# A change to a kernel

A Trainium2 kernel in raw Bass. Each change is traced through the code before it is run; then its result is given, and at the end why.

## The inputs

From the reference program:

~~~python
kernel_name = 'mk_pixart_resid_d1_seqx_r4_2f8f26'
~~~

The reference program's inputs, by name, type and shape:

~~~text
x: float32 [2, 1024, 256]
ctx_1024: float32 [2, 154, 256]
condB_tau: float32 [2]
fside_BxS2_0: float32 [2, 154]
L0_xcond_Wq: float32 [256, 256]
L0_xcond_bq: float32 [256]
L0_xcond_Wk: float32 [256, 256]
L0_xcond_bk: float32 [256]
L0_xcond_Wv: float32 [256, 256]
L0_xcond_bv: float32 [256]
L0_xcond_Wo: float32 [256, 256]
L0_xcond_bo: float32 [256]
L0_ffn_router_w: float32 [256, 8]
L0_ffn_router_b: float32 [8]
L0_ffn_w1: float32 [8, 256, 2048]
L0_ffn_b1: float32 [8, 2048]
L0_ffn_w2: float32 [8, 1024, 256]
L0_ffn_b2: float32 [8, 256]
~~~

## The kernel

This version passes the check below. Parts that the changes do not touch are left out, as marked.

~~~python
from contextlib import ExitStack
import numpy as np
import concourse.bass as bass
from concourse import mybir
ALU = mybir.AluOpType
ACT = mybir.ActivationFunctionType
AX_X = mybir.AxisListType.X
F32 = mybir.dt.float32
BF16 = mybir.dt.bfloat16
I32 = mybir.dt.int32
U32 = mybir.dt.uint32
P = 128
BATCH, SEQ, DIM = 2, 1024, 256
HEADS, HDIM = 16, 16
CTX = 154
CTX_PAD = 160
HEAD_ROWS = 128
REST = CTX - HEAD_ROWS
EXPERTS, HIDDEN = 8, 1024
EPS = 1e-5
SCALE = HDIM ** -0.5
TOKENS = BATCH * SEQ
TILES = TOKENS // P
CHUNK = 512
CHUNKS = TOKENS // CHUNK
CHUNKS_LAST = CHUNKS - 1
TPC = CHUNK // P
KD = DIM // P
GROUPS = HEADS // 4
SLOT_TILES = TOKENS // P + EXPERTS - 1
QUARTERS = 4
HQ = HIDDEN // QUARTERS
KH = HQ // P
HIDDEN_BLOCKS = 2 * KH
BANK = 512
Q_PARTS = (0, 0, 1, 1, 0, 2)
K_PARTS = (0, 1, 0, 1, 2, 0)
SPLIT = len(Q_PARTS) * HDIM
STACK = SPLIT + 3
STACK_T = STACK + 3
HEADS_PER_BANK = BANK // CTX
SCORE_BANKS = -(-HEADS // HEADS_PER_BANK)
UNITS_PER_GROUP = 5
UNITS = GROUPS * UNITS_PER_GROUP
EXPERT_W = KD * 2 * HQ + KH * DIM
EARLY_EXPERTS = 2
MAX_AT = 0
UNIT_AT = 5
OUT_PERIOD = 4
TURN_O, NORMALISE, TURN_ON, COPY_ON, PROJECT, RESIDUAL, NORM2, TURN_X2, COPY_X2, ROUTE, LOGITS = 2, 3, 4, 5, 5, 6, 8, 10, 11, 12, 13
Q_AT = {2: (-1, 17), 3: (0, 18)}
PROBS = 6
WARM_UPS = 20
GATHERS = 4
RING = 3
ROUND_AT = 1.5 * 2.0 ** 30
MAX_TILES = TOKENS // P
ARGMAX_AT = {0: (CHUNKS_LAST, 2), 1: (CHUNKS_LAST, 6)}
RANK_AT = {0: (CHUNKS_LAST, 3), 1: (CHUNKS_LAST, 7)}
PLACE_AT = {0: (CHUNKS_LAST, 4), 1: (CHUNKS_LAST, 8)}
def constants():
    p = np.arange(P)
    parts = {
        "ident": np.eye(P),
        "upper": (p[:, None] < p[None, :]) * 1.0,
        "minus_lane": np.tile(-p, (P, 1)),
        "first_expert": np.tile(EXPERTS - np.arange(EXPERTS), (P, 1)),
        "room_rounded": np.tile(ROUND_AT + P * p, (P, 1)),
        "token_number": P * np.arange(TILES)[None, :] + p[:, None] + 1,
        "slot_start": np.tile(P * np.arange(SLOT_TILES), (P, 1)),
        "room_start": np.tile(TOKENS * np.arange(EXPERTS), (P, 1)),
        "of_expert": (p[:, None] // MAX_TILES == np.arange(EXPERTS)[None, :]) * 1.0,
        "within_room": P * (p % MAX_TILES)[:, None],
        "one8": np.ones((P, EXPERTS)),
        "spare_row": 1 + TOKENS + np.stack([np.tile(p[:, None], (1, SLOT_TILES)),
                                            P * np.arange(SLOT_TILES)[None, :] + p[:, None]], axis=1).reshape(P, -1),
        "rest_rows": ((p[:, None] // 32 == np.arange(4)[None, :]) & (p[:, None] % 32 < REST)) * 1.0,
    }
    at, spans = 0, {}
    for name, a in parts.items():
        spans[name] = (at, at + a.shape[1])
        at += a.shape[1]
    return np.concatenate([np.asarray(a, np.float32) for a in parts.values()], axis=1), spans
CONSTANTS, SPANS = constants()
def build(nc, x, ctx_t, tau, delta, wq, bq, wk, bk, wv, bv, wo, bo, rw, rb, weights, b1, b2, const, ones, minus_ones, out,
          q_parts, k_parts, d_parts, rows):
    ctx = ExitStack()
    early = ExitStack()
    with ctx:
        def sb(name, shape, dt=F32, stack=ctx):
            return stack.enter_context(nc.sbuf_tensor(name, shape, dt))
        def bank(name):
            return ctx.enter_context(nc.psum_tensor(name, [P, BANK], F32))
        def sem(name):
            return ctx.enter_context(nc.semaphore(name))
        consts = sb("consts", [P, CONSTANTS.shape[1]])
        slot_row = sb("slot_row", [P, 2, SLOT_TILES], U32)
        tile_expert = sb("tile_expert", [1, SLOT_TILES], I32)
        def const_of(name):
            return consts[:, SPANS[name][0]:SPANS[name][1]]
        ident = const_of("ident")
        ident_b = sb("ident_b", [P, P], BF16)[:, :]
        b1_sb = sb("b1_sb", [P, QUARTERS * EXPERTS, HIDDEN_BLOCKS])
        sb("first_experts", [P, EARLY_EXPERTS * EXPERT_W], stack=early)
        q_stack = sb("q_stack", [P, 3, HEADS, CHUNK], BF16, early)
        xn = sb("xn", [P, 2, TPC, DIM], stack=early)
        xn_t = sb("xn_t", [P, KD, CHUNK], stack=early)
        q_split = sb("q_split", [P, KD, 3, CHUNK], BF16, early)
        q_rest = sb("q_rest", [P, KD, CHUNK], stack=early)
        k_stack = sb("k_stack", [P, BATCH, HEADS, CTX_PAD], BF16, early)
        wq_sb = sb("wq_sb", [P, KD, DIM], stack=early)
        wk_sb = sb("wk_sb", [P, KD, DIM], stack=early)
        wv_sb = sb("wv_sb", [P, KD, DIM], stack=early)
        row_max = sb("row_max", [P, 2, TPC, HEADS], stack=early)
        max_rest = sb("max_rest", [P, TPC, HEADS], stack=early)
        max_split = sb("max_split", [P, TPC, 3, HEADS], BF16, early)
        max_t = sb("max_t", [P, 2, CHUNK], BF16, early)
        v_main = sb("v_main", [P, BATCH, HEADS, 32], stack=early)
        v_rest = sb("v_rest", [P, BATCH, GROUPS, 4, 32], stack=early)
        probs = sb("probs", [P, PROBS, CHUNK], stack=early)
        x_sb = sb("x_sb", [P, TILES, DIM], stack=early)
        attn_t = sb("attn_t", [P, 2, GROUPS, CHUNK], stack=early)
        inverse = sb("inverse", [P, TPC, HEADS], stack=early)
        attn = sb("attn", [P, TPC, DIM], stack=early)
        attn_nt = sb("attn_nt", [P, TPC, KD, P], stack=early)
        row_buf = sb("row_buf", [P, TPC, 2 * DIM], stack=early)
        x2n_t = sb("x2n_t", [P, TPC, KD, P], stack=early)
        bo_sb = sb("bo_sb", [P, DIM], stack=early)
        wo_sb = sb("wo_sb", [P, KD, DIM], stack=early)
        rw_sb = sb("rw_sb", [P, KD, EXPERTS], stack=early)
        rb_sb = sb("rb_sb", [P, EXPERTS], stack=early)
        bq_sb = sb("bq_sb", [P, KD], stack=early)
        bk_sb = sb("bk_sb", [P, KD], stack=early)
        bv_sb = sb("bv_sb", [P, DIM], stack=early)
        tau_sb = sb("tau_sb", [P, BATCH], stack=early)
        stats1 = sb("stats1", [P, TILES, 6], stack=early)
        mv1 = sb("mv1", [P, TILES, 2], stack=early)
        var1 = sb("var1", [P, TILES], stack=early)
        rstd1 = sb("rstd1", [P, TILES], stack=early)
        stats2 = sb("stats2", [P, TILES, 6], stack=early)
        mv2 = sb("mv2", [P, TILES, 2], stack=early)
        var2 = sb("var2", [P, TILES], stack=early)
        rstd2 = sb("rstd2", [P, TILES], stack=early)
        warm = sb("warm", [P, CHUNK], BF16, early)
        minus_half = sb("minus_half", [P, TPC], stack=early)
        logits = sb("logits", [P, TILES, EXPERTS], stack=early)
        upper_b = sb("upper_b", [P, P], BF16, early)
        ones_b = sb("ones_b", [P, P], BF16, early)
        setup = early.enter_context(ExitStack())
        v_tmp = sb("v_tmp", [P, BATCH, 2, DIM], stack=setup)
        ctx_sb = sb("ctx_sb", [P, KD, BATCH, CTX_PAD], stack=setup)
        k_full = sb("k_full", [P, BATCH, KD, CTX_PAD], stack=setup)
        k_rest = sb("k_rest", [P, BATCH, KD, CTX_PAD], stack=setup)
        k_split = sb("k_split", [P, BATCH, KD, 3, CTX_PAD], BF16, setup)
        delta_sb = sb("delta_sb", [BATCH, CTX], stack=setup)
        delta_rest = sb("delta_rest", [BATCH, CTX], stack=setup)
        delta_split = sb("delta_split", [BATCH, 3, CTX], BF16, setup)
        setup.close()
        best = sb("best", [P, TILES], stack=early)
        key = sb("key", [P, TPC, EXPERTS], stack=early)
        onehot_b = sb("onehot_b", [P, TILES, EXPERTS], BF16, early)
        before = sb("before", [P, CHUNKS, EXPERTS], BF16, early)
        chunk_count = sb("chunk_count", [P, EXPERTS], stack=early)
        place = sb("place", [P, TPC, EXPERTS], stack=early)
        slot = sb("slot", [P, TILES], stack=early)
        room = sb("room", [P, TILES], stack=early)
        slot_lane = sb("slot_lane", [P, TILES], stack=early)
        room_hot = sb("room_hot", [P, TILES, P], stack=early)
        token_at = sb("token_at", [P, TILES, P], stack=early)
        first_tokens = sb("first_tokens", [P, P], stack=early)
        room_tokens = sb("room_tokens", [P, P], stack=early)
        rounded = sb("rounded", [P, EXPERTS], stack=early)
        last_slot = sb("last_slot", [P, EXPERTS], stack=early)
        span_of = sb("span_of", [P, 2, EXPERTS], stack=early)
        room_span = sb("room_span", [P, 2], stack=early)
        room_slot = sb("room_slot", [P, 1], stack=early)
        room_used = sb("room_used", [P, 1], stack=early)
        room_to_slot = sb("room_to_slot", [P, SLOT_TILES], stack=early)
        unused = sb("unused", [P, SLOT_TILES], stack=early)
        spare = sb("spare", [P, 2, SLOT_TILES], stack=early)
        ended = sb("ended", [1, SLOT_TILES, EXPERTS], stack=early)
        expert_f = sb("expert_f", [1, SLOT_TILES], stack=early)
        early.close()
        w_sb = sb("w_sb", [P, 2 * EXPERTS, EXPERT_W])
        b2_sb = sb("b2_sb", [P, EXPERTS, DIM])
        slot_in = sb("slot_in", [P, GATHERS, 2 * DIM])
        w1_now = sb("w1_now", [P, RING, KD, 2 * HQ])
        hidden = sb("hidden", [P, RING, HIDDEN_BLOCKS, P])
        gate = sb("gate", [P, RING, KH, P])
        act_ut = sb("act_ut", [P, RING, KH, P])
        y_acc = sb("y_acc", [P, SLOT_TILES, DIM])
        slot_xt = sb("slot_xt", [P, SLOT_TILES, KD, P])
        banks = [bank(f"bank{n}") for n in range(8)]
        score_ps, st_ps, o_ps, work_ps = banks[0:2], banks[2:4], banks[4:6], banks[6:8]
        h_ps, y_ps, xin_ps = banks[0:3], banks[3:6], banks[6:8]
        s_consts = sem("s_consts")
        s_x = [sem(f"s_x{c}") for c in range(CHUNKS)]
        s_q_weights = sem("s_q_weights")
# ... lines 199 to 243 left out
        score_ready = sem("score_ready")
        max_done = sem("max_done")
        max_parts = sem("max_parts")
        mt_ready = sem("mt_ready")
# ... lines 248 to 258 left out
        logits_ready = sem("logits_ready")
        logits_done = sem("logits_done")
        onehot_done = sem("onehot_done")
        before_done = sem("before_done")
        rank_ready = sem("rank_ready")
        rank_read = sem("rank_read")
        hots_done = sem("hots_done")
        first_ready = sem("first_ready")
# ... lines 267 to 282 left out
        def stack_slot(c):
            return (c + 2) % 3
        def route_due(c, i, table):
            return [chunk for chunk, at in table.items() if (c, i) == at]
        def out_ps(t):
            n = t % TPC if t >= TILES - TPC else 0
            return (work_ps, score_ps, st_ps, o_ps)[n]
        def slot_used(sem_of, engine, n, j):
            if j < RING:
                back = j + SLOT_TILES - max(i for i in range(SLOT_TILES) if i % RING == j)
            else:
                back = RING
            if not isinstance(n, int) or n >= back:
                engine.wait_ge(sem_of, n - back + 1)
        STEPS = SCORE_BANKS * TPC
        SCHEDULE = [(c, i) for c in range(-1, CHUNKS) for i in range(STEPS)] + [(CHUNKS, 0), (CHUNKS, 1)]
        def due(c, i, step):
            chunk, n = divmod(STEPS * (c - 1) + i - step, STEPS)
            return [TPC * chunk + n // OUT_PERIOD] if 0 <= chunk < CHUNKS - 1 and n in range(0, TPC * OUT_PERIOD, OUT_PERIOD) else []
        def score_bank(c, i):
            return (score_ps + st_ps)[i % 4] if c == 0 else score_ps[i % 2]
        def unit_due(c, i, lag):
            chunk, unit = divmod(STEPS * c + i - UNIT_AT - lag, STEPS)
            return [(chunk, unit)] if 0 <= chunk < CHUNKS and unit < UNITS else []
        def q_due(c, i, step):
            return [chunk for chunk, at in Q_AT.items() if (c, i) == (at[0], at[1] + step)]
# ... lines 309 to 336 left out
            def store_q(c):
                sp.wait_ge(q_low, c + 1)
                sp.dma_start(q_parts[c].rearrange("(m p) w s -> p m (w s)", p=P),
                             q_split[:, :, :, :].rearrange("p m w s -> p m (w s)")).then_inc(q_stored, 16)
            def load_q(c):
                sp.wait_ge(q_stored, 16 * (c + 1))
                if c >= 3:
                    sp.wait_ge(st_ready, UNITS * (c - 2))
                for n, part in enumerate(Q_PARTS):
                    src = q_parts[c][:, part, :].rearrange("(h d) s -> d h s", d=HDIM)
                    sp.dma_start(q_stack[HDIM * n:HDIM * (n + 1), stack_slot(c), :, :], src).then_inc(q_loaded[c], 16)
            def store_k(b):
                sp.wait_ge(k_split_done, b + 1)
                sp.dma_start(k_parts[b].rearrange("(m p) w s -> p m (w s)", p=P),
                             k_split[:, b, :, :, :].rearrange("p m w s -> p m (w s)")).then_inc(k_stored[b], 16)
            def load_k(b):
                src = d_parts[b].rearrange("w (o s) -> w o s", o=1).to_broadcast([3, HEADS, CTX])
                sp.dma_start(k_stack[SPLIT:STACK, b, :, 0:CTX], src).then_inc(k_loaded[b], 16)
                sp.wait_ge(k_stored[b], 16)
                for n, part in enumerate(K_PARTS):
                    src = k_parts[b][:, part, 0:CTX].rearrange("(h d) s -> d h s", d=HDIM)
                    sp.dma_start(k_stack[HDIM * n:HDIM * (n + 1), b, :, 0:CTX], src).then_inc(k_loaded[b], 16)
            def store_rows(t):
                sp.wait_ge(ln2_done, t + 1)
                sp.dma_start(rows[P * t:P * (t + 1), :], row_buf[:, t % TPC, :]).then_inc(rows_stored[t % TPC], 16)
            def load_experts(q, first, last):
                for e in range(first, last):
                    sp.dma_start(w_sb[:, (q % 2) * EXPERTS + e, :], weights[q, :, e, :]).then_inc(s_quarter[q], 16)
# ... lines 365 to 410 left out
        def _(pool):
            pool.memset(row_buf[:, 0, :], 0.0).then_inc(pool_ready, 1)
            pool.memset(minus_half[:, :], -0.5).then_inc(pool_ready, 1)
            pool.memset(k_stack[0:STACK, :, :, CTX:CTX_PAD], 0.0).then_inc(pool_ready, 1)
            pool.memset(v_main[:, :, :, :], 0.0).then_inc(pool_ready, 1)
            pool.memset(v_rest[:, :, :, :, :], 0.0).then_inc(pool_ready, 1)
            def power(var, rstd, mv, t0, n, signal):
                pool.tensor_scalar(var[:, t0:t0 + n], mv[:, t0:t0 + n, 1], EPS, None, ALU.add).then_inc(pool_step, 1)
                count[0] += 1
                pool.wait_ge(pool_step, count[0])
                pool.tensor_tensor(rstd[:, t0:t0 + n], var[:, t0:t0 + n], minus_half[:, 0:n],
                                   ALU.pow).then_inc(signal, 1)
            count = [0]
            def power1(c):
                pool.wait_ge(ln1_stats, c + 1)
                if c == 0:
                    pool.wait_ge(pool_ready, 2)
                power(var1, rstd1, mv1, TPC * c, TPC, rstd1_done)
            def add_bo(c):
                pool.wait_ge(ln1_done, c + 1)
                if c == 0:
                    pool.wait_ge(s_out_weights, 64)
                at = x_sb[:, TPC * c:TPC * (c + 1), :]
                pool.tensor_tensor(at, at, bo_sb[:, :].rearrange("p (o n) -> p o n", o=1).to_broadcast([P, TPC, DIM]),
                                   ALU.add).then_inc(x_biased, 1)
            def power2(t):
                pool.wait_ge(ln2_stats, t + 1)
                power(var2, rstd2, mv2, t, 1, rstd2_done)
# ... lines 439 to 447 left out
                pool.tensor_tensor(v_main[:, b, :, 0:HDIM], v_tmp[:, b, 0, :].rearrange("p (h d) -> p h d", d=HDIM),
                                   bv_sb[:, :].rearrange("p (h d) -> p h d", d=HDIM), ALU.add).then_inc(v_done, 1)
                pool.wait_ge(v_copied, 2 * b + 2)
                pool.tensor_tensor(v_tmp[:, b, 1, :], v_tmp[:, b, 1, :], bv_sb[:, :], ALU.add).then_inc(v_biased, 1)
                pool.wait_ge(v_biased, b + 1)
                pool.tensor_tensor(v_rest[:, b, :, :, 0:HDIM],
                                   v_tmp[:, b, 1, :].rearrange("p (g j d) -> p g j d", g=GROUPS, j=4), wide,
                                   ALU.mult).then_inc(v_done, 1)
                pool.tensor_copy(v_rest[:, b, :, :, HDIM],
                                 mask.rearrange("p (o j) -> p o j", o=1).to_broadcast([P, GROUPS, 4])).then_inc(v_done, 1)
            pool.memset(v_main[:, :, :, HDIM:HDIM + 1], 1.0).then_inc(v_done, 1)
            power1(2)
            for c, i in SCHEDULE:
                for t in due(c, i, RESIDUAL):
                    power2(t)
                if c == 0 and i == 8:
                    power1(3)
                if c == -1 and i == 12:
                    add_bo(0)
                    add_bo(1)
                if c == 0 and i == 12:
                    add_bo(2)
                    add_bo(3)
            for t in range(TILES - TPC, TILES):
                power2(t)
            pool.wait_ge(routed, 2)
            pool.wait_ge(zeros_stored, 16)
            for n in range(TPC):
                pool.wait_ge(rows_stored[n], 16 * CHUNKS)
            def gather(j):
                if j >= GATHERS:
                    pool.wait_ge(xin_ready, j - GATHERS + 1)
                    pool.wait_ge(y_started, j - GATHERS + 1)
                pool.indirect_dma_start(slot_in[:, j % GATHERS, :], None, rows,
                                        bass.IndirectOffsetOnAxis(slot_row[:, 0, j:j + 1], 0)).then_inc(gathered[j % GATHERS], 16)
            for j in range(GATHERS):
                gather(j)
            pool.wait_ge(s_biases, 32)
            for j in range(SLOT_TILES):
                expert = pool.value_load(tile_expert[0:1, j:j + 1], min_val=0, max_val=EXPERTS - 1)
                pool.wait_ge(gathered[j % GATHERS], 16 * (j // GATHERS + 1))
                pool.tensor_tensor(y_acc[:, j, :], slot_in[:, j % GATHERS, DIM:2 * DIM],
                                   b2_sb[:, bass.ds(expert, 1), :].rearrange("p o n -> p (o n)"),
                                   ALU.add).then_inc(y_started, 1)
                if j + GATHERS < SLOT_TILES:
                    gather(j + GATHERS)
            for j in range(SLOT_TILES):
                pool.wait_ge(y_added, SLOT_TILES * (QUARTERS - 1) + j + 1)
                pool.indirect_dma_start(out, bass.IndirectOffsetOnAxis(slot_row[:, 1, j:j + 1], 0), y_acc[:, j, :],
                                        None).then_inc(s_out, 16)
            pool.wait_ge(s_out, 16 * SLOT_TILES)
        @block.tensor
        def _(pe):
            pe.wait_ge(warm_ready, 1)
            for _ in range(WARM_UPS):
                pe.matmul(st_ps[0][:, :], warm[:, 0:P], warm[:, :], start=True, stop=True)
            pe.wait_ge(s_consts, 16)
            def turn_x(c):
                pe.wait_ge(ln1_done, c + 1)
                if c >= 1:
                    pe.wait_ge(q_rest_done, KD * c)
                if c == 3:
                    pe.wait_ge(mt_copied, 1)
                for k in range(KD):
                    for t in range(TPC):
                        ins = pe.transpose(work_ps[k][:, P * t:P * (t + 1)], xn[:, c % 2, t, P * k:P * (k + 1)], ident)
                    ins.then_inc(xt_ready, 1)
            def project_q(c):
                pe.wait_ge(xt_copied, KD * (c + 1))
                if c == 0:
                    pe.wait_ge(s_q_weights, 32)
                for m in range(KD):
                    for k in range(KD):
                        ins = pe.matmul(work_ps[m][:, :], wq_sb[:, k, P * m:P * (m + 1)], xn_t[:, k, :],
                                        start=(k == 0), stop=(k == KD - 1))
                    ins.then_inc(q_ready, 1)
            def scores(c, i):
                n = STEPS * c + i
                if n == 0:
                    pe.wait_ge(pool_ready, 5)
                    pe.wait_ge(ones_loaded, 64)
                    pe.wait_ge(k_split_done, 1)
                if i == 0 and c in (0, 2):
                    pe.wait_ge(k_loaded[c // 2], 16 * (len(K_PARTS) + 1))
                if i == 0:
                    pe.wait_ge(q_loaded[c], 16 * len(Q_PARTS))
                if n == 2:
                    pe.wait_ge(v_copied, 2 * BATCH)
                if c == 0 and n >= 4:
                    pe.wait_ge(max_done, n - 3)
                if c > 0:
                    pe.wait_ge(max_done, n - 1)
                t, first = i // SCORE_BANKS, HEADS_PER_BANK * (i % SCORE_BANKS)
                for h in range(first, min(first + HEADS_PER_BANK, HEADS)):
                    at = CTX * (h - first)
                    ins = pe.matmul(score_bank(c, i)[:, at:at + CTX], q_stack[0:STACK, stack_slot(c), h, P * t:P * (t + 1)],
                                    k_stack[0:STACK, c // 2, h, 0:CTX], start=True, stop=True)
                ins.then_inc(score_ready, 1)
            def turn_max(c):
                pe.wait_ge(max_parts, c + 1)
                pe.wait_ge(ident_ready, 1)
                if c >= 2:
                    pe.wait_ge(x2t_copied, TPC * (c - 1))
                pe.wait_ge(q_rest_done, KD * (CHUNKS if c >= 1 else 3))
                turned = work_ps[1][0:3 * HEADS, 0:CHUNK // 2].bitcast(BF16)
                for t in range(TPC):
                    ins = pe.transpose(turned[:, P * t:P * (t + 1)],
                                       max_split[:, t, :, :].rearrange("p w h -> p (w h)"), ident_b)
                ins.then_inc(mt_ready, 1)
            def scores_t(c, u):
# ... lines 558 to 565 left out
                if j < 0:
                    for j in range(4):
                        ins = pe.matmul(st_ps[n % 2][32 * j:32 * j + 32, :],
                                        k_stack[0:STACK_T, c // 2, 4 * g + j, HEAD_ROWS:CTX_PAD],
                                        q_stack[0:STACK_T, stack_slot(c), 4 * g + j, :], start=True, stop=True)
                else:
                    ins = pe.matmul(st_ps[n % 2][:, :], k_stack[0:STACK_T, c // 2, 4 * g + j, 0:HEAD_ROWS],
                                    q_stack[0:STACK_T, stack_slot(c), 4 * g + j, :], start=True, stop=True)
                ins.then_inc(st_ready, 1)
            def values_rest(c, g):
                group = GROUPS * c + g
                pe.wait_ge(probs_ready, UNITS_PER_GROUP * group + 1)
                if group >= 2:
                    pe.wait_ge(o_copied, group - 1)
                pe.matmul(o_ps[group % 2][:, :], v_rest[:, c // 2, g, :, :].rearrange("p j n -> p (j n)"),
                          probs[:, UNITS_PER_GROUP * group % PROBS, :], start=True, stop=False,
                          skip_group_check=True).then_inc(pv_done, 1)
            def values(c, g):
                group = GROUPS * c + g
                n = UNITS_PER_GROUP * group + 1
                pe.wait_ge(probs_ready, n + 4)
                for j in range(4):
                    pe.matmul(o_ps[group % 2][32 * j:32 * j + 32, :], v_main[:, c // 2, 4 * g + j, :],
                              probs[:, (n + j) % PROBS, :], start=False, stop=True,
                              skip_group_check=True).then_inc(pv_done, 1)
            def rank(c, ps):
                pe.wait_ge(onehot_done, c + 1)
                pe.wait_ge(before_done, c + 1)
                if c == 0:
                    pe.wait_ge(max_done, STEPS * CHUNKS)
                if c == 1:
                    pe.wait_ge(rank_read, 1)
                if c == 2:
                    pe.wait_ge(on_ready, TILES)
                def all_tiles(ap, n):
                    return ap.rearrange("p (o e) -> p o e", o=1).to_broadcast([P, n, EXPERTS])
                ranks = ps[:, 0:TPC * EXPERTS]
                if c == CHUNKS - 1:
                    totals = ps[:, TPC * EXPERTS:(TPC + 1) * EXPERTS]
                    pe.matmul(totals, ones_b[:, :], before[:, c, :], start=True, stop=False)
                    for t in range(TPC):
                        pe.matmul(totals, ones_b[:, :], onehot_b[:, TPC * c + t, :], start=False, stop=(t == TPC - 1))
                pe.matmul(ranks, upper_b[:, :], onehot_b[:, TPC * c:TPC * (c + 1), :].rearrange("p t e -> p (t e)"),
                          start=True, stop=False)
                for t in range(TPC - 1):
                    pe.matmul(ranks[:, EXPERTS * (t + 1):].rearrange("p (t e) -> p t e", e=EXPERTS), ones_b[:, :],
                              all_tiles(onehot_b[:, TPC * c + t, :], TPC - 1 - t), start=False, stop=False)
                pe.matmul(ranks.rearrange("p (t e) -> p t e", e=EXPERTS), ones_b[:, :], all_tiles(before[:, c, :], TPC),
                          start=False, stop=True).then_inc(rank_ready, 1)
            def collect(first, last, ps, signal):
                for t in range(first, last):
                    pe.wait_ge(hots_done, t + 1)
                    ins = pe.matmul(ps[:, 0:P], room_hot[:, t, :], token_at[:, t, :], start=(t == first), stop=(t == last - 1))
                ins.then_inc(signal, 1)
            def turn_o(t):
# ... lines 621 to 626 left out
                if c == CHUNKS - 1:
                    pe.wait_ge(rank_read, CHUNKS - 2)
                    pe.wait_ge(max_done, STEPS * CHUNKS)
                    pe.wait_ge(probs_ready, UNITS * CHUNKS)
                pe.wait_ge(q_rest_done, KD * CHUNKS)
# ... lines 632 to 635 left out
            def turn_on(t):
                pe.wait_ge(on_ready, t + 1)
                if t > 0 and t % TPC == 0:
                    pe.wait_ge(x2t_copied, t)
                elif t % TPC >= 2 and t < TILES - TPC:
                    pe.wait_ge(x2t_copied, t - 1)
                pe.wait_ge(mt_copied, min(t // TPC + 2, CHUNKS))
                for k in range(KD):
                    ins = pe.transpose(out_ps(t)[1][:, P * k:P * (k + 1)], attn[:, t % TPC, P * k:P * (k + 1)], ident)
                ins.then_inc(on_turned, 1)
            def project_out(t):
                pe.wait_ge(on_copied, t + 1)
                if t % TPC >= 2 and t < TILES - TPC:
                    pe.wait_ge(logits_done, t - 1)
                if t == TILES - 1:
                    pe.wait_ge(rank_read, CHUNKS - 1)
                if t == 0:
                    pe.wait_ge(s_out_weights, 64)
                for k in range(KD):
                    ins = pe.matmul(out_ps(t)[0][:, 0:DIM], attn_nt[:, t % TPC, k, :], wo_sb[:, k, :],
                                    start=(k == 0), stop=(k == KD - 1))
                ins.then_inc(proj_ready, 1)
            def turn_x2(t):
                pe.wait_ge(ln2_done, t + 1)
                if t % TPC < TPC - 1 and t < TILES - TPC:
                    pe.wait_ge(on_copied, t + 2)
                if t == TILES - 1:
                    pe.wait_ge(first_copied, 1)
                for k in range(KD):
                    ins = pe.transpose(out_ps(t)[1][:, P * k:P * (k + 1)], row_buf[:, t % TPC, P * k:P * (k + 1)], ident)
                ins.then_inc(x2t_ready, 1)
# ... lines 667 to 671 left out
                    pe.wait_ge(x2_done, TPC * (t // TPC + 1))
                    pe.wait_ge(logits_done, t)
                else:
                    pe.wait_ge(x2_done, t + 1)
                for k in range(KD):
                    ins = pe.matmul(out_ps(t)[0][:, 0:EXPERTS], x2n_t[:, t % TPC, k, :], rw_sb[:, k, :],
                                    start=(k == 0), stop=(k == KD - 1))
                ins.then_inc(logits_ready, 1)
            turn_x(0)
            project_q(0)
            pe.wait_ge(s_k_inputs, 64)
            for b, ps in enumerate((score_ps, o_ps)):
                for m in range(KD):
                    for k in range(KD):
                        ins = pe.matmul(ps[m][:, 0:CTX_PAD], wk_sb[:, k, P * m:P * (m + 1)], ctx_sb[:, k, b, :],
                                        start=(k == 0), stop=(k == KD - 1))
                    ins.then_inc(k_ready, 1)
            turn_x(1)
            project_q(1)
            pe.wait_ge(s_v_inputs, 32)
            pe.wait_ge(k_split_done, BATCH)
            for b in range(BATCH):
                for k in range(KD):
                    ins = pe.matmul(st_ps[b][:, 0:DIM], ctx_sb[:, k, b, 0:HEAD_ROWS], wv_sb[:, k, :],
                                    start=(k == 0), stop=(k == KD - 1))
                ins.then_inc(v_ready, 1)
                for j in range(4):
                    for k in range(KD):
                        ins = pe.matmul(o_ps[b][32 * j:32 * j + 32, 0:DIM], ctx_sb[:, k, b, HEAD_ROWS:CTX_PAD],
                                        wv_sb[:, k, :], start=(k == 0), stop=(k == KD - 1))
                ins.then_inc(v_ready, 1)
            for c, i in SCHEDULE:
                for chunk in q_due(c, i, 0):
                    turn_x(chunk)
                for chunk in q_due(c, i, 1):
                    project_q(chunk)
                if c + 1 < CHUNKS:
                    scores(c + 1, i)
                for chunk, unit in unit_due(c, i, 0):
                    scores_t(chunk, unit)
                for chunk, unit in unit_due(c, i, 1):
                    if unit % UNITS_PER_GROUP == 0:
                        values_rest(chunk, unit // UNITS_PER_GROUP)
                    if unit % UNITS_PER_GROUP == UNITS_PER_GROUP - 1:
                        values(chunk, unit // UNITS_PER_GROUP)
                for chunk in route_due(c, i, RANK_AT):
                    rank(chunk, score_ps[0])
                if 0 <= c < CHUNKS and i == MAX_AT:
                    turn_max(c)
                for at, step in ((ROUTE, route), (TURN_O, turn_o), (PROJECT, project_out), (TURN_X2, turn_x2),
                                 (TURN_ON, turn_on)):
                    for t in due(c, i, at):
                        step(t)
            for step in (turn_o, turn_on):
                for t in range(TILES - TPC, TILES):
                    step(t)
            for t in range(TILES - TPC, TILES):
                if t == TILES - 1:
                    rank(CHUNKS - 2, out_ps(t)[0])
                project_out(t)
            pe.wait_ge(on_copied, TILES)
            collect(0, TILES - TPC, out_ps(TILES - 1)[1], first_ready)
            for step in (turn_x2, route):
                for t in range(TILES - TPC, TILES):
                    step(t)
            rank(CHUNKS - 1, score_ps[0])
            collect(TILES - TPC, TILES, work_ps[1], rest_ready)
            pe.wait_ge(rooms_done, 2)
            pe.matmul(st_ps[0][:, 0:SLOT_TILES], room_tokens[:, :], room_to_slot[:, :], start=True,
                      stop=True).then_inc(info_ready, 1)
            experts = [None] * SLOT_TILES
            def load_expert(j):
                experts[j] = pe.value_load(tile_expert[0:1, j:j + 1], min_val=0, max_val=EXPERTS - 1)
            def turn_in(j):
                pe.wait_ge(gathered[j % GATHERS], 16 * (j // GATHERS + 1))
                if j >= 2:
                    pe.wait_ge(xin_copied, j - 1)
                for k in range(KD):
                    ins = pe.transpose(xin_ps[j % 2][:, P * k:P * (k + 1)], slot_in[:, j % GATHERS, P * k:P * (k + 1)], ident)
                ins.then_inc(xin_ready, 1)
            def up(n, j):
                slot_used(biased, pe, n, j)
                pe.wait_ge(w1_moved, n + 1)
                for m in range(HIDDEN_BLOCKS):
                    for k in range(KD):
                        ins = pe.matmul(h_ps[j % RING][:, P * m:P * (m + 1)], w1_now[:, j % RING, k, P * m:P * (m + 1)],
                                        slot_xt[:, j, k, :], start=(k == 0), stop=(k == KD - 1))
                ins.then_inc(h_ready, 1)
            def down(n, j, buffer):
                slot_used(y_added, pe, n, j)
                pe.wait_ge(u_ready, n + 1)
                for k in range(KH):
                    at = KD * 2 * HQ + k * DIM
                    ins = pe.matmul(y_ps[j % RING][:, 0:DIM], act_ut[:, j % RING, k, :],
                                    w_sb[:, bass.ds(buffer + experts[j], 1), at:at + DIM].rearrange("p o n -> p (o n)"),
                                    start=(k == 0), stop=(k == KH - 1))
                ins.then_inc(y_ready, 1)
            pe.wait_ge(routed, 2)
            load_expert(0)
            turn_in(0)
            turn_in(1)
            for j in range(SLOT_TILES):
                pe.wait_ge(xin_copied, j + 1)
                up(j, j)
                if j + 1 < SLOT_TILES:
                    load_expert(j + 1)
                if j + 2 < SLOT_TILES:
                    turn_in(j + 2)
                if j >= 2:
                    down(j - 2, j - 2, 0)
            with pe.Fori(1, QUARTERS, 1) as q:
                buffer = pe.snap((q % 2) * EXPERTS)
                other = pe.snap(((q + 1) % 2) * EXPERTS)
                for j in range(SLOT_TILES):
                    n = SLOT_TILES * q + j
                    up(n, j)
                    down(n - 2, (j - 2) % SLOT_TILES, buffer if j >= 2 else other)
            n = SLOT_TILES * QUARTERS
            for back in (2, 1):
                down(n - back, SLOT_TILES - back, ((QUARTERS - 1) % 2) * EXPERTS)
        @block.scalar
        def _(act):
            def copy_xt(c):
                for k in range(KD):
                    act.wait_ge(xt_ready, KD * c + k + 1)
                    if c >= 1 and k == 0:
                        act.wait_ge(q_ready, KD * c)
                    act.activation(xn_t[:, k, :], work_ps[k][:, :], ACT.Copy).then_inc(xt_copied, 1)
            def q_highs(c):
                if c == 0:
                    act.wait_ge(s_q_weights, 32)
                for m in range(KD):
                    act.wait_ge(q_ready, KD * c + m + 1)
                    if c >= 1 and m == 0:
                        act.wait_ge(q_stored, 16 * c)
                    act.activation(q_split[:, m, 0, :], work_ps[m][:, :], ACT.Identity,
                                   bias=bq_sb[:, m:m + 1]).then_inc(q_high, 1)
            def copy_max(c):
                act.wait_ge(mt_ready, c + 1)
                if c >= 2:
                    act.wait_ge(max_loaded, 16 * (c - 1))
                act.activation(max_t[0:3 * HEADS, c % 2, :], work_ps[1][0:3 * HEADS, 0:CHUNK // 2].bitcast(BF16),
                               ACT.Copy).then_inc(mt_copied, 1)
            def load_max(c):
                act.wait_ge(mt_copied, c + 1)
                act.dma_start(q_stack[STACK:STACK_T, stack_slot(c), :, :],
                              max_t[0:3 * HEADS, c % 2, :]).then_inc(max_loaded, 16)
            def exps(c, u):
                n = UNITS * c + u
                act.wait_ge(st_ready, n + 1)
                if n >= PROBS:
                    act.wait_ge(pv_done, n - PROBS + 1)
                act.activation(probs[:, n % PROBS, :], st_ps[n % 2][:, :], ACT.Exp, scale=SCALE).then_inc(probs_ready, 1)
            def copy_o(c, g):
                group = GROUPS * c + g
                act.wait_ge(pv_done, UNITS_PER_GROUP * (group + 1))
                if c >= 2:
                    act.wait_ge(o_turned, TPC * (c - 1))
                act.activation(attn_t[:, c % 2, g, :], o_ps[group % 2][:, :], ACT.Copy).then_inc(o_copied, 1)
            def copy_on(t):
                act.wait_ge(on_turned, t + 1)
                if t >= TPC:
                    act.wait_ge(proj_ready, t - TPC + 1)
                act.activation(attn_nt[:, t % TPC, :, :].rearrange("p k n -> p (k n)"), out_ps(t)[1][:, 0:DIM],
                               ACT.Copy).then_inc(on_copied, 1)
            def copy_x2(t):
                act.wait_ge(x2t_ready, t + 1)
                if t >= TPC:
                    act.wait_ge(logits_ready, t - TPC + 1)
                act.activation(x2n_t[:, t % TPC, :, :].rearrange("p k n -> p (k n)"), out_ps(t)[1][:, 0:DIM],
                               ACT.Copy).then_inc(x2t_copied, 1)
            copy_xt(0)
            q_highs(0)
            copy_xt(1)
            q_highs(1)
            for b in range(BATCH):
                for ps, dst in ((st_ps, v_tmp[:, b, 0, :]), (o_ps, v_tmp[:, b, 1, :])):
                    act.wait_ge(v_ready, 2 * b + (1 if ps is st_ps else 2))
                    act.activation(dst, ps[b][:, 0:DIM], ACT.Copy).then_inc(v_copied, 1)
            for c, i in SCHEDULE:
                for t in due(c, i, COPY_ON):
                    copy_on(t)
                for t in due(c, i, COPY_X2):
                    copy_x2(t)
                if 0 <= c < CHUNKS and i == MAX_AT + 1:
                    copy_max(c)
                    load_max(c)
                for chunk in q_due(c, i, 0):
                    copy_xt(chunk)
                for chunk in q_due(c, i, 1):
                    q_highs(chunk)
                for chunk, unit in unit_due(c, i, 0):
                    exps(chunk, unit)
                for chunk, unit in unit_due(c, i, 1):
                    if unit % UNITS_PER_GROUP == UNITS_PER_GROUP - 1:
                        copy_o(chunk, unit // UNITS_PER_GROUP)
            for t in range(TILES - TPC, TILES):
                copy_on(t)
            act.wait_ge(first_ready, 1)
            act.activation(first_tokens[:, :], out_ps(TILES - 1)[1][:, 0:P], ACT.Copy).then_inc(first_copied, 1)
            for t in range(TILES - TPC, TILES):
                copy_x2(t)
            def copy_in(j):
                act.wait_ge(xin_ready, j + 1)
                act.activation(slot_xt[:, j, :, :].rearrange("p k n -> p (k n)"), xin_ps[j % 2][:, 0:DIM],
                               ACT.Copy).then_inc(xin_copied, 1)
            def move_w1(n, j, buffer):
                slot_used(h_ready, act, n, j)
                act.activation(w1_now[:, j % RING, :, :].rearrange("p k n -> p (k n)"),
                               w_sb[:, bass.ds(buffer + experts[j], 1), 0:KD * 2 * HQ].rearrange("p o n -> p (o n)"),
                               ACT.Copy).then_inc(w1_moved, 1)
            def gates(n, j):
                slot_used(u_ready, act, n, j)
                act.wait_ge(biased, n + 1)
                act.activation(gate[:, j % RING, :, :], hidden[:, j % RING, KH:2 * KH, :], ACT.Sigmoid).then_inc(gate_ready, 1)
            def load_expert(j):
                experts[j] = act.value_load(tile_expert[0:1, j:j + 1], min_val=0, max_val=EXPERTS - 1)
            experts = [None] * SLOT_TILES
            act.wait_ge(routed, 2)
            load_expert(0)
            act.wait_ge(quarter_ready, 1)
            move_w1(0, 0, 0)
            copy_in(0)
            copy_in(1)
            for j in range(SLOT_TILES):
                if j + 1 < SLOT_TILES:
                    load_expert(j + 1)
                    move_w1(j + 1, j + 1, 0)
                else:
                    act.wait_ge(quarter_ready, 2)
                    move_w1(j + 1, 0, EXPERTS)
                if j + 2 < SLOT_TILES:
                    copy_in(j + 2)
                gates(j, j)
            with act.Fori(1, QUARTERS, 1) as q:
                buffer = act.snap((q % 2) * EXPERTS)
                other = act.snap(((q + 1) % 2) * EXPERTS)
                for j in range(SLOT_TILES):
                    n = SLOT_TILES * q + j
                    if j + 1 < SLOT_TILES:
                        move_w1(n + 1, j + 1, buffer)
                    else:
                        act.wait_ge(quarter_ready, q + 2)
                        move_w1(n + 1, 0, other)
                    gates(n, j)
        @block.vector
        def _(dve):
            count = [0]
            def step(ins):
                ins.then_inc(dve_step, 1)
                count[0] += 1
            def settle():
                dve.wait_ge(dve_step, count[0])
            def split3(full, rest, high, mid, low, signal):
                settle()
                step(dve.tensor_copy(high, full))
                settle()
                step(dve.tensor_tensor(rest, full, high, ALU.subtract))
                settle()
                step(dve.tensor_copy(mid, rest))
                settle()
                dve.tensor_tensor(low, rest, mid, ALU.subtract).then_inc(signal, 1)
            def stats1_of(c):
                dve.wait_ge(s_x[c], 16)
                for t in range(TPC * c, TPC * (c + 1)):
                    step(dve.bn_stats(stats1[:, t, :], x_sb[:, t, :]))
                settle()
                for t in range(TPC * c, TPC * (c + 1)):
                    ins = dve.bn_aggr(mv1[:, t, :], stats1[:, t, :])
                ins.then_inc(ln1_stats, 1)
            def norm1(c):
                dve.wait_ge(rstd1_done, c + 1)
                if c >= 2:
                    dve.wait_ge(xt_ready, KD * (c - 1))
                for t in range(TPC):
                    n = TPC * c + t
                    ins = dve.tensor_scalar(xn[:, c % 2, t, :], x_sb[:, n, :], mv1[:, n, 0:1], rstd1[:, n:n + 1],
                                            ALU.subtract, ALU.mult)
                ins.then_inc(ln1_done, 1)
            def rest_of_q(c):
# ... lines 952 to 958 left out
                dve.tensor_tensor(q_split[:, :, 2, :], q_rest[:, :, :], q_split[:, :, 1, :],
                                  ALU.subtract).then_inc(q_low, 1)
            def split_k(b, ps):
                for m in range(KD):
                    dve.wait_ge(k_ready, KD * b + m + 1)
                    step(dve.tensor_scalar(k_full[:, b, m, :], ps[m][:, 0:CTX_PAD], bk_sb[:, m:m + 1], tau_sb[:, b:b + 1],
                                           ALU.add, ALU.mult))
                split3(k_full[:, b, :, :], k_rest[:, b, :, :], k_split[:, b, :, 0, :], k_split[:, b, :, 1, :],
                       k_split[:, b, :, 2, :], k_split_done)
            dve.memset(warm[:, :], 0.0).then_inc(warm_ready, 1)
            stats1_of(0)
            norm1(0)
# ... lines 971 to 976 left out
            dve.wait_ge(s_k_inputs, 64)
            split_k(0, score_ps)
            split_k(1, o_ps)
            rest_of_q(1)
            stats1_of(2)
# ... lines 982 to 988 left out
            def maxes(c, i):
                n = STEPS * c + i
                t, first = i // SCORE_BANKS, HEADS_PER_BANK * (i % SCORE_BANKS)
                k = min(HEADS_PER_BANK, HEADS - first)
                dve.wait_ge(score_ready, n + 1)
                dve.tensor_reduce(row_max[:, c % 2, t, first:first + k],
                                  score_bank(c, i)[:, 0:k * CTX].rearrange("p (h s) -> p h s", s=CTX), AX_X,
                                  ALU.max).then_inc(max_done, 1)
            def split_max(c):
                dve.wait_ge(max_done, STEPS * (c + 1))
                if c >= 1:
                    dve.wait_ge(mt_ready, c)
                split3(row_max[:, c % 2, :, :], max_rest[:, :, :], max_split[:, :, 0, :], max_split[:, :, 1, :],
                       max_split[:, :, 2, :], max_parts)
# ... lines 1003 to 1022 left out
            def stats2_of(t):
                dve.wait_ge(x2_done, t + 1)
                step(dve.bn_stats(stats2[:, t, :], row_buf[:, t % TPC, DIM:2 * DIM]))
                settle()
                dve.bn_aggr(mv2[:, t, :], stats2[:, t, :]).then_inc(ln2_stats, 1)
            def norm2(t):
                dve.wait_ge(rstd2_done, t + 1)
                dve.tensor_scalar(row_buf[:, t % TPC, 0:DIM], row_buf[:, t % TPC, DIM:2 * DIM], mv2[:, t, 0:1],
                                  rstd2[:, t:t + 1], ALU.subtract, ALU.mult).then_inc(ln2_done, 1)
            def logits_of(t):
                dve.wait_ge(logits_ready, t + 1)
                if t == 0:
                    dve.wait_ge(s_out_weights, 64)
                dve.tensor_tensor(logits[:, t, :], out_ps(t)[0][:, 0:EXPERTS], rb_sb[:, :], ALU.add).then_inc(logits_done, 1)
            def wide_e(ap):
                return ap.rearrange("p (t o) -> p t o", o=1).to_broadcast([P, TPC, EXPERTS])
            def row_e(ap):
                return ap.rearrange("p (o e) -> p o e", o=1).to_broadcast([P, TPC, EXPERTS])
# ... lines 1041 to 1053 left out
            def count_before(c):
                dve.wait_ge(onehot_done, c)
                step(dve.tensor_reduce(chunk_count[:, :], onehot_b[:, TPC * (c - 1):TPC * c, :].rearrange("p t e -> p e t"),
                                       AX_X, ALU.add))
                settle()
                if c == 1:
                    dve.wait_ge(before_done, 1)
                dve.tensor_tensor(before[:, c, :], before[:, c - 1, :], chunk_count[:, :], ALU.add).then_inc(before_done, 1)
            def place_of(c, ps):
                at = slice(TPC * c, TPC * (c + 1))
                dve.wait_ge(rank_ready, c + 1)
                dve.tensor_tensor(place[:, :, :], ps[:, 0:TPC * EXPERTS].rearrange("p (t e) -> p t e", e=EXPERTS),
                                  onehot_b[:, at, :], ALU.mult).then_inc(rank_read, 1)
                dve.wait_ge(rank_read, c + 1)
                step(dve.tensor_reduce(slot[:, at], place[:, :, :], AX_X, ALU.add))
                settle()
                step(dve.tensor_scalar(room[:, at], slot[:, at], -(P - 1) / 2, ROUND_AT, ALU.add, ALU.add))
                settle()
                step(dve.scalar_tensor_tensor(slot_lane[:, at], room[:, at], ROUND_AT, slot[:, at], ALU.subtract, ALU.subtract))
            def hots_of(c):
                settle()
                for t in range(TPC * c, TPC * (c + 1)):
                    dve.tensor_scalar(room_hot[:, t, :], const_of("room_rounded"), room[:, t:t + 1], None, ALU.is_equal)
                    dve.tensor_scalar(token_at[:, t, :], const_of("minus_lane"), slot_lane[:, t:t + 1],
                                      const_of("token_number")[:, t:t + 1], ALU.is_equal, ALU.mult).then_inc(hots_done, 1)
            for c, i in SCHEDULE:
# ... lines 1080 to 1084 left out
                if c + 1 < CHUNKS:
                    maxes(c + 1, i)
                    if i == STEPS - 1:
                        split_max(c + 1)
                for t in due(c, i, RESIDUAL):
# ... lines 1090 to 1093 left out
                for chunk in route_due(c, i, PLACE_AT):
                    place_of(chunk, score_ps[0])
                    hots_of(chunk)
                if i == 8 and c == 0:
# ... lines 1098 to 1114 left out
            argmax(CHUNKS - 1)
            place_of(CHUNKS - 1, score_ps[0])
            hots_of(CHUNKS - 1)
            totals = score_ps[0][:, TPC * EXPERTS:(TPC + 1) * EXPERTS]
            step(dve.tensor_scalar(rounded[:, :], totals, (P - 1) / 2, ROUND_AT, ALU.add, ALU.add))
            settle()
# ... lines 1121 to 1150 left out
            def both(ap):
                return ap.rearrange("p (o j) -> p o j", o=1).to_broadcast([P, 2, SLOT_TILES])
            token_of = st_ps[0][:, 0:SLOT_TILES]
            dve.wait_ge(info_ready, 1)
            step(dve.tensor_scalar(unused[:, :], token_of, 0.0, None, ALU.is_equal))
# ... lines 1156 to 1162 left out
            def bias(n, j, first):
                slot_used(u_ready, dve, n, j)
                dve.wait_ge(h_ready, n + 1)
                b1_now = b1_sb[:, bass.ds(first + experts[j], 1), :].rearrange("p o (m n) -> p (o m) n", n=1)
                dve.tensor_tensor(hidden[:, j % RING, :, :], h_ps[j % RING][:, :].rearrange("p (m n) -> p m n", n=P),
                                  b1_now.to_broadcast([P, HIDDEN_BLOCKS, P]), ALU.add).then_inc(biased, 1)
            def gated(n, j):
                slot_used(y_ready, dve, n, j)
                dve.wait_ge(gate_ready, n + 1)
                dve.tensor_tensor(act_ut[:, j % RING, :, :], hidden[:, j % RING, 0:KH, :], gate[:, j % RING, :, :],
                                  ALU.mult).then_inc(u_ready, 1)
            def add_y(n, j):
                dve.wait_ge(y_ready, n + 1)
                if isinstance(n, int) and n < SLOT_TILES:
                    dve.wait_ge(y_started, j + 1)
                dve.tensor_tensor(y_acc[:, j, :], y_ps[j % RING][:, 0:DIM], y_acc[:, j, :], ALU.add).then_inc(y_added, 1)
# ... lines 1179 to 1202 left out
def kernel(**inputs):
# ... lines 1204 to 1210 left out
    arrays = {
# ... lines 1212 to 1225 left out
        "minus_ones": np.tile(np.where(np.arange(CTX_PAD) < CTX, -1.0, 0.0).astype(mybir.dt.np(BF16)),
# ... lines 1227 to 1230 left out
    for name, value in arrays.items():
        value = np.ascontiguousarray(value)
        feeds[f"in_{name}_dram"] = value
        args.append(nc.dram_tensor(f"in_{name}_dram", value.shape, mybir.dt.from_np(value.dtype), kind="ExternalInput").ap())
    args.append(nc.dram_tensor("out_dram", (TOKENS + P * SLOT_TILES, DIM), F32, kind="ExternalOutput").ap())
    args.append(nc.dram_tensor("q_parts", (CHUNKS, DIM, 3, CHUNK), BF16).ap())
    args.append(nc.dram_tensor("k_parts", (BATCH, DIM, 3, CTX_PAD), BF16).ap())
    args.append(nc.dram_tensor("d_parts", (BATCH, 3, CTX), BF16).ap())
    args.append(nc.dram_tensor("rows", (TOKENS + P, 2 * DIM), F32).ap())
# ... lines 1240 to 1243 left out
~~~

## The check

Each version is built for the chip and then run in the instruction-level simulator with its race detector on. The run must end, and the outputs must be finite and agree with the reference within bounds. A version can fail by a data race, a semaphore race, a deadlock, NaN or inf, wrong values, a read of memory that it has not written, or a refusal by the build. The simulator fills memory that was never written with NaN and refuses most reads of bytes that still belong to an earlier tile.

## Change 1, to the kernel above

~~~diff
--- before.py
+++ after.py
@@ -51,6 +51,8 @@
 Q_AT = {2: (-1, 17), 3: (0, 18)}
 PROBS = 6
 WARM_UPS = 20
+BUSY_BEFORE_O, BUSY_BEFORE_FIRST, BUSY_BEFORE_RANK = 5, 8, 4
+BUSY_BEFORE_REST, BUSY_BEFORE_ROOMS, BUSY_BEFORE_FFN = 6, 3, 18
 GATHERS = 4
 RING = 3
 ROUND_AT = 1.5 * 2.0 ** 30
@@ -142,6 +144,7 @@
         var2 = sb("var2", [P, TILES], stack=early)
         rstd2 = sb("rstd2", [P, TILES], stack=early)
         warm = sb("warm", [P, CHUNK], BF16, early)
+        sigmoid_of = sb("sigmoid_of", [P, 1], stack=early)
         minus_half = sb("minus_half", [P, TPC], stack=early)
         logits = sb("logits", [P, TILES, EXPERTS], stack=early)
         upper_b = sb("upper_b", [P, P], BF16, early)
@@ -498,9 +501,11 @@
             pool.wait_ge(s_out, 16 * SLOT_TILES)
         @block.tensor
         def _(pe):
+            def keep_busy(n, ps):
+                for _ in range(n):
+                    pe.matmul(ps[:, :], warm[:, 0:P], warm[:, :], start=True, stop=True)
             pe.wait_ge(warm_ready, 1)
-            for _ in range(WARM_UPS):
-                pe.matmul(st_ps[0][:, :], warm[:, 0:P], warm[:, :], start=True, stop=True)
+            keep_busy(WARM_UPS, st_ps[0])
             pe.wait_ge(s_consts, 16)
             def turn_x(c):
                 pe.wait_ge(ln1_done, c + 1)
@@ -722,6 +727,9 @@
                                  (TURN_ON, turn_on)):
                     for t in due(c, i, at):
                         step(t)
+            pe.wait_ge(max_done, STEPS * CHUNKS)
+            pe.wait_ge(rank_read, CHUNKS - 2)
+            keep_busy(BUSY_BEFORE_O, score_ps[1])
             for step in (turn_o, turn_on):
                 for t in range(TILES - TPC, TILES):
                     step(t)
@@ -730,15 +738,20 @@
                     rank(CHUNKS - 2, out_ps(t)[0])
                 project_out(t)
             pe.wait_ge(on_copied, TILES)
+            keep_busy(BUSY_BEFORE_FIRST, score_ps[1])
             collect(0, TILES - TPC, out_ps(TILES - 1)[1], first_ready)
             for step in (turn_x2, route):
                 for t in range(TILES - TPC, TILES):
                     step(t)
+            keep_busy(BUSY_BEFORE_RANK, o_ps[0])
             rank(CHUNKS - 1, score_ps[0])
+            keep_busy(BUSY_BEFORE_REST, o_ps[1])
             collect(TILES - TPC, TILES, work_ps[1], rest_ready)
+            keep_busy(BUSY_BEFORE_ROOMS, o_ps[1])
             pe.wait_ge(rooms_done, 2)
             pe.matmul(st_ps[0][:, 0:SLOT_TILES], room_tokens[:, :], room_to_slot[:, :], start=True,
                       stop=True).then_inc(info_ready, 1)
+            keep_busy(BUSY_BEFORE_FFN, o_ps[1])
             experts = [None] * SLOT_TILES
             def load_expert(j):
                 experts[j] = pe.value_load(tile_expert[0:1, j:j + 1], min_val=0, max_val=EXPERTS - 1)
@@ -865,6 +878,7 @@
                 for chunk, unit in unit_due(c, i, 1):
                     if unit % UNITS_PER_GROUP == UNITS_PER_GROUP - 1:
                         copy_o(chunk, unit // UNITS_PER_GROUP)
+            act.activation(sigmoid_of[:, :], minus_half[:, 0:1], ACT.Sigmoid)
             for t in range(TILES - TPC, TILES):
                 copy_on(t)
             act.wait_ge(first_ready, 1)
~~~

### Trace

1. The diff, hunk by hunk.
 - Hunk 1 adds six integers: 5, 8, 4, 6, 3, 18.
 - Hunk 2 adds SBUF tensor `sigmoid_of` [P,1] F32 between `warm` and `minus_half`, moving later `early` tensors.
 - Hunk 3 adds helper `keep_busy(n, ps)`: n bf16 matmuls reading `warm`, writing 512 columns of one bank, no semaphore. The warm-up becomes `keep_busy(WARM_UPS, st_ps[0])`.
 - Hunk 4, after PE's schedule loop: waits `max_done` and `rank_read`, then 5 matmuls into `score_ps[1]` (bank 1).
 - Hunk 5: 8 into `score_ps[1]` before the first `collect`; 4 into `o_ps[0]` (bank 4) before the last rank; 6, 3 and 18 into `o_ps[1]` (bank 5) around the last collect and the info matmul.
 - Hunk 6: ACT writes `sigmoid_of` from `minus_half[:, 0:1]` after its schedule loop.

2. Space. The persistent tensors before `early` hold 634 const columns (2536 bytes) plus 184 + 92 + 256 + 512, which is 3580 bytes. Early tensors from `first_experts` through `rstd2` sum to 183032; `warm` ends at 184056. Then `sigmoid_of` 4, `minus_half` 16, `logits` 512, `upper_b` and `ones_b` 512 reach 185100. The tail from `best` to `expert_f` adds 19612, giving 204712, larger than the `setup` group's 17772. The total is 208292 against about 212,800 usable, so about 4,500 bytes remain. Rounding small tensors up to 32 bytes would add a few hundred. It fits.

3. Is `warm` still intact late? Tensors after `early.close()` reuse the region. Relative to its start: `w_sb` ends at 98304, `b2_sb` 106496, `slot_in` 114688, `w1_now` 126976, `hidden` 133120, `gate` 136192, `act_ut` 139264, `y_acc` 162816, `slot_xt` 186368. `warm` at 183032..184056 lies in `slot_xt`, slots 19 and 20 (1024 bytes each from 162816). Weight loads and gathers stay below it. Those slots are written by `copy_in(19)` and `copy_in(20)` after `act.wait_ge(xin_ready, j + 1)`, that is 20 and 21. PE raises these counts in `turn_in(19)` and `turn_in(20)`, behind all busy matmuls; the Trainium skill's TensorE page says matmuls start and complete in program order. The reads are finished by then. The initial value comes from DVE's memset through `warm_ready`.

4. `sigmoid_of` and `minus_half`. Is `minus_half` written before ACT reads it? It is Pool's second memset. PE waits `pool_ready` 5 before scores n = 0, and ACT's `exps` waits on `st_ready` from later PE work, so the value -0.5 is present. It is only read afterwards until `copy_in(20)`, on ACT itself. `sigmoid_of` has no reader. SBUF operands are legal for ACT, and Sigmoid is already used by `gates`. The shift keeps element alignment.

5. Hunk 4 waits. HEADS_PER_BANK = 512 // 154 = 3, SCORE_BANKS = 6, STEPS = 24. `maxes` runs 4 × 24 = 96 times, so `max_done` 96 is reachable. `rank_read` 2 comes from `place_of(0)` and `place_of(1)` at (3,4) and (3,8), before the DVE loop ends; the ranks they need were issued inside PE's loop. The waits do not close a cycle on the printed lines. Bank 1's score readers are done at `max_done` 96, and the ranks used bank 0. The 5 matmuls have no outstanding reader.

6. Hunk 5, before the first collect. `out_ps(t)` for t = 12..15 gives work, score, st, o. Bank 1 received `turn_on(13)`, read by `copy_on(13)`. `pe.wait_ge(on_copied, TILES)` stands just ahead of the 8 matmuls, so that read has ended. `turn_x2(13)` later writes bank 1 from the same engine.

7. Before the last rank: `keep_busy(BUSY_BEFORE_RANK, o_ps[0])`. What was bank 4's latest use? For t = 15, n = 15 % 4 = 3, so `out_ps(15)[0]` is `o_ps[0]`. The preceding loop ends with `route(15)`, whose printed lines include `pe.matmul(out_ps(t)[0][:, 0:EXPERTS], ...)` and `ins.then_inc(logits_ready, 1)`. The DVE reader is `dve.wait_ge(logits_ready, t + 1)`, then `tensor_tensor(logits[:, t, :], out_ps(t)[0][:, 0:EXPERTS], ...)`, which raises `logits_done`.

8. Does anything hold the 4 matmuls until `logits_done` reaches 16? `keep_busy` contains only matmuls. The call directly follows `route(15)`. The left-out lines of `route` are at its head, ahead of the logits matmuls, and no wait there can cover a read of a result not yet produced. `rank(CHUNKS - 1, ...)` does wait `onehot_done` 4, which depends on those logits, but it follows the busy matmuls. The suspicion stands: PE writes bank 4, columns 0..511, all partitions, while DVE reads columns 0..7 after `logits_ready` 16.

9. Timing along that path: DVE can start only after `route(15)`'s matmul completes, while the next PE instruction is already queued without a wait. The bytes are the same, so this is both an unordered read and write and a two-engine access to one bank and quadrant; the PSUM page of the skill calls that a collision. Since `warm` is zero, a late DVE read would also take zero logits. No semaphore orders the pair on any schedule.

10. Remaining busy groups. Bank 5 before the last collect follows rank 3, whose `onehot_done` 4 wait implies tile 15's logits and so `copy_x2(15)`'s read of bank 5; `first_copied` was awaited by `turn_x2(15)`. The 3 and 18 later matmuls in bank 5 precede its next user, `down(2, ...)` through `y_ps[2]`, also on PE. Nothing further is found.

11. Weighing: space, `warm`'s lifetime, the sigmoid and bank 1 and 5 uses all close. The single fault is bank 4 after `route(15)`, and it is unordered on every schedule. Wrong logits would be a later symptom; the race detector should meet the unordered access first. The forecast is a data race between PE's busy matmuls and DVE's `logits_of(15)`.

Verdict before the run: it fails with a data race (chance of passing: 4 in 100).

### Result

The version failed with a data race.

~~~text
PsumBankConflict: PSUM bank conflict (core 0): DVE READ(bank4) and the earlier PE WRITE(bank4) both use PSUM bank 4, partitions 0-31, and nothing orders them: the earlier instruction is PE instruction #812 and engine DVE is only synchronized with PE instructions through #808.
Prior Instruction I-2224 :  PE Matmult out=[dt.float32@bank4_set:[[512, 128], [1, 512]]] in=[dt.bfloat16@warm_set:[[512, 128], [1, 512]], dt.bfloat16@warm_set:[[512, 128], [1, 128]]] start_tensor_calc=True stop_tensor_calc=True tile_size=(128, 128) tile_position=(0, 0) 
Current Instruction I-6055 : DVE TensorTensor wait:S[logits_ready]>=16 out=[dt.float32@logits_set+120:[[128, 128], [1, 8]]] in=[dt.float32@bank4_set:[[512, 128], [1, 8]], dt.float32@rb_sb_set:[[8, 128], [1, 8]]] op=AluOpType.add  update:S[logits_done]++1
~~~

## Trying a fix

Steps 7 to 9 found this fault. PE #812 is the last of `keep_busy(BUSY_BEFORE_RANK, o_ps[0])`'s four matmuls; DVE waits `logits_ready` 16, which covers PE only through #808, `route(15)`, and then reads bank 4. The four need a bank with no reader outstanding.

~~~diff
--- before.py
+++ after.py
@@ -744,5 +744,5 @@
                 for t in range(TILES - TPC, TILES):
                     step(t)
-            keep_busy(BUSY_BEFORE_RANK, o_ps[0])
+            keep_busy(BUSY_BEFORE_RANK, o_ps[1])
             rank(CHUNKS - 1, score_ps[0])
             keep_busy(BUSY_BEFORE_REST, o_ps[1])
~~~

Bank 5 last held `turn_x2(15)`'s result, read by `copy_x2(15)`. `route(15)` consumes that copy, so its left-out head very likely waits `x2t_copied` 16 before the busy matmuls. The older `first_tokens` read ended at `first_copied`. No count or space changes, and `logits_of(15)` keeps bank 4 to itself. The risks are that unseen wait and a fault hidden behind the first; the other busy groups traced clean. Chance of passing: 91 in 100.

The patched version passed the check.

The pass confirms that bank 5 is free at that point and that no second fault hid behind the first; the patched version was not run on a chip. The patch cures the fault: all four fillers stay, with no wait added, and nothing of the change is given up. A `pe.wait_ge(logits_done, TILES)` ahead of the fillers would also mend it, but would hold them back. The forecast guessed at `route`'s left-out head, marked as very likely.

## Why change 1 failed

The rule comes from the message and from the Trainium skill's PSUM page: TensorE and VectorE must not use one bank and quadrant at once, and the hardware does not arbitrate. Before the change, PE's next step after `route(15)` was the last rank, whose `onehot_done` wait stood between the logits and any later write.

On a chip the run could go wrong (not run): a collision raises an error and can corrupt the read, and a late read takes zeros, since `warm` is zero.

The trace in hindsight. The forecast was right, and steps 7 and 8 decided it. The byte sums of step 2 recount to 208292, with about 4,500 left, and `warm` does fall in `slot_xt` slots 19 and 20. Step 8 touched left-out lines of `route`, but argued soundly that a wait ahead of the logits matmuls cannot cover a read of their result. Step 5 spoke for the printed lines only. The pass of the patched version settles, for the simulator, the doubts over space, the new waits, `warm`'s late reads, `sigmoid_of` and the remaining fillers in banks 1 and 5.

To carry over. When filler matmuls are added on PE, find every access that another engine makes to their bank and check that it is ordered, either before the fillers by a wait that PE has already passed, or after them; a wait inside the next real step comes too late to put an access before the fillers.
